# A change to a kernel

A Trainium2 kernel in raw Bass. Each change is traced through the code before it is run; then its result is given, and at the end why.

## The inputs

From the reference program:

~~~python
kernel_name = 'mk_adaln_ffn_d1_seqx_r4_5d8ffc'
~~~

The reference program's inputs, by name, type and shape:

~~~text
x: float32 [2, 1024, 256]
cond_2048: float32 [2, 512]
L0_cond_q_weight: float32 [256, 256]
L0_cond_k_weight: float32 [256, 256]
L0_cond_v_weight: float32 [256, 256]
L0_cond_w_weight: float32 [256, 256]
L0_cond_u_weight: float32 [256, 256]
L0_ffn_weight: float32 [256, 256]
L0_ffn_bias: float32 [256]
L0_ffn_delta_w: float32 [256, 8]
L0_ffn_delta_act: float32 [1]
~~~

## The kernel

This version passes the check below. Parts that the changes do not touch are left out, as marked.

~~~python
from contextlib import ExitStack
import math
import concourse.bass as bass
from concourse import mybir
ALU = mybir.AluOpType
ACT = mybir.ActivationFunctionType
AXIS_X = mybir.AxisListType.X
F32 = mybir.dt.float32
BF16 = mybir.dt.bfloat16
I32 = mybir.dt.int32
P = 128
BANK = 512
BANKS = 8
# ... lines 14 to 17 left out
DEMOD_EPS = 1e-8
QUANT_BLOCK = 32
# ... lines 20 to 23 left out
DELTA_BETA = 4.0
DELTA_RANGE = 0.5
def adaln_ffn_program(nc, x, cond, q_weight, k_weight, v_weight, w_weight, u_weight,
                      ffn_weight, ffn_bias, ffn_delta_w, ffn_delta_act, out):
    B, S, H = x.shape
    NH = 16
    D = H // NH
    SCALE = float(D) ** -0.5
    C = H // P
    KT = S // P
    PAIRS = B * C
    G = 4
    HALVES = P // (G * D)
    QH = S // BANK
    NB = H // QUANT_BLOCK
    SEG = len(Q_PART)
    STACK = SEG * D
    HEAD_W = 2 * D
    S_BUFS = 3
    P_BUFS = 4
    assert H % P == 0 and HALVES == 2 and QH == 2 and G * HEAD_W == P and STACK + 2 <= P
    STEPS = HALVES * QH * KT
    PIECES = [(k, j, 2) for k in range(STEPS - 1) for j in (0, 2)] + [(STEPS - 1, j, 1) for j in range(G)]
    NPIECES = len(PIECES)
    assert NPIECES % S_BUFS == 0 and STEPS % P_BUFS == 0
# ... lines 49 to 70 stand in the diff
            return ctx.enter_context(nc.sbuf_tensor(name, shape, dt))
        def sem(name):
            return ctx.enter_context(nc.semaphore(name))
        probs = sb("probs", [P, P_BUFS * G * BANK], F32)
        x_sb = probs[:, 0:B * KT * H].rearrange("p (b k h) -> p b k h", b=B, k=KT)
        w_raw = probs[:, B * KT * H:B * KT * H + 5 * C * H].rearrange("p (m c i) -> p m c i", m=5, c=C)
        attn_T = sb("attn_T", [P, PAIRS, S], F32)
        qk_f32 = attn_T[:, 0:2, :]
        qk_rest = attn_T[:, 2:4, :]
        xn_T = sb("xn_T", [P, C, B * S], F32)
        wqk_T = sb("wqk_T", [P, 2, C, H], F32)
# ... lines 82 to 84 left out
        ffn_w3 = sb("ffn_w3", [P, 3, C, H], BF16)
        styles = sb("styles", [P, B, 2 * H], F32)
        v_sb = sb("v_sb", [P, PAIRS, KT, P], F32)
        x_res = sb("x_res", [P, B, KT, H], F32)
        ffn_tmp = sb("ffn_tmp", [P, 4, C * H], F32)
        v_cur = sb("v_cur", [P, HALVES, KT, G, HEAD_W], F32)
        parts = sb("parts", [P, 2, 2, 3, S], BF16)
        parts_dram = nc.dram_tensor("parts_dram", [PAIRS, 2, 3, P, S], BF16, kind="Internal").ap()
        w_styled = parts[:].rearrange("p a m i s -> p (a m i s)").bitcast(F32)
# ... lines 94 to 110 stand in the diff
        ln = sb("ln", [P, 4, B * KT], F32)
        delta = sb("delta", [P, 2, C * NB + 1], F32)
        small = sb("small", [P, 5, 2, 2 * NB], F32)
        norms = sb("norms", [P, PAIRS], F32)
        bound = sb("bound", [PAIRS, 3, P], F32)
        wait_taker = sb("wait_taker", [P, 1], F32)
        block_pow2 = sb("block_pow2", [P, 2, 2, 2 * NB], F32)
        flag = sb("flag", [P, 1], I32)
# ... lines 119 to 121 left out
        ps = ctx.enter_context(nc.psum_tensor("ps", [P, BANKS, BANK], F32))
# ... lines 123 to 129 left out
        w_loaded, x_loaded, cond_loaded, ffn_loaded = (sem(n) for n in ("w_loaded", "x_loaded", "cond_loaded", "ffn_loaded"))
        qk_w_loaded, s2_loaded, x_b1_loaded = (sem(n) for n in ("qk_w_loaded", "s2_loaded", "x_b1_loaded"))
        parts_stored = [sem(f"parts_stored{i}") for i in range(PAIRS)]
        consts_made = sem("consts_made")
        x_styled = sem("x_styled")
        w_styled_done = sem("w_styled_done")
        squares_summed = sem("squares_summed")
        demod_eps = sem("demod_eps")
        demod_root = sem("demod_root")
        demod_done = sem("demod_done")
# ... lines 140 to 143 left out
        job_done = sem("job_done")
        evacuated = [sem(f"evacuated{i}") for i in range(BANKS)]
        split_done = sem("split_done")
        delta_ready = sem("delta_ready")
        delta_read = sem("delta_read")
        ffn_quantised = sem("ffn_quantised")
        squared = sem("squared")
# ... lines 151 to 153 left out
        flag_ready = sem("flag_ready")
        guard_rows = sem("guard_rows")
        stack_loaded = [sem(f"stack_loaded{i}") for i in range(HALVES)]
        v_ready = sem("v_ready")
# ... lines 158 to 160 left out
        chunk_read = sem("chunk_read")
# ... lines 162 to 168 left out
        attn_over = sem("attn_over")
        x_again = sem("x_again")
        x_biased = sem("x_biased")
        cond_ready = sem("cond_ready")
# ... lines 173 to 180 stand in the diff
        ffn_ready = sem("ffn_ready")
        y_ready = sem("y_ready")
        out_stored = [sem(f"out_stored{i}") for i in range(2)]
# ... lines 184 to 189 stand in the diff
        def wait_evacuated(engine, n):
            engine.wait_ge(evacuated[n % BANKS], n // BANKS + 1)
        block = ctx.enter_context(nc.Block())
        @block.sync
        def _(sp):
            for b in range(B):
                sp.dma_start(styles[:, b, :], cond[b:b + 1, :].partition_broadcast(P)).then_inc(cond_loaded, 16)
# ... lines 197 to 201 left out
            with nc.allow_non_contiguous_dma("a column of 128 style values per batch element and chunk"):
                for b in range(B):
                    for c in range(C):
                        sp.dma_start(s2_col[:, b * C + c:b * C + c + 1],
                                     cond[b, H + c * P:H + (c + 1) * P].rearrange("(p o) -> p o", o=1)).then_inc(s2_loaded, 16)
            sp.dma_start(ffn_tmp[:, 0, :].rearrange("p (c i) -> p c i", c=C),
                         ffn_weight.rearrange("(c p) i -> p c i", p=P)).then_inc(ffn_loaded, 16)
            sp.dma_start(delta[:, 0, 0:C * NB].rearrange("p (c n) -> p c n", c=C),
                         ffn_delta_w.rearrange("(c p) n -> p c n", p=P)).then_inc(ffn_loaded, 16)
# ... lines 211 to 222 stand in the diff
                    for s in range(SEG):
# ... lines 224 to 234 stand in the diff
                n = a * QH + qh
                sp.wait_ge(chunk_read, r * CHUNKS + n + 1 + 2)
                for j in range(G):
                    row = a * G * D + j * D
                    sp.dma_start(attn_T[row:row + D, r, qh * BANK:(qh + 1) * BANK],
                                 fin[j * HEAD_W:j * HEAD_W + D, 2 + n % 2, :]).then_inc(chunk_stored[n % 2], 16)
# ... lines 241 to 273 left out
        def _(pool):
            nc.gpsimd.memset(ident[:], 0.0).then_inc(pool_step, 1)
            nc.gpsimd.memset(head_ones[:], 1.0).then_inc(pool_step, 1)
            pool.wait_ge(pool_step, 2)
            nc.gpsimd.affine_select(out=ident[:], in_=ident[:], compare_op=ALU.not_equal, fill=1.0, base=0,
                                    pattern=[[-1, P]], channel_multiplier=1).then_inc(pool_step, 1)
            nc.gpsimd.affine_select(out=head_ones[:], in_=head_ones[:], compare_op=ALU.is_ge, fill=0.0, base=0,
                                    pattern=[[0, G], [-D, P // D]], channel_multiplier=1).then_inc(pool_step, 1)
            pool.wait_ge(pool_step, 4)
            nc.gpsimd.affine_select(out=head_ones[:], in_=head_ones[:], compare_op=ALU.is_ge, fill=0.0, base=D - 1,
# ... lines 284 to 314 stand in the diff
                    v_cur[:, a, :, :, 0:D],
                    v_sb[:, r, :, a * G * D:(a + 1) * G * D].rearrange("p k (j d) -> p k j d", j=G)).then_inc(v_ready, 1)
# ... lines 317 to 328 stand in the diff
                nc.gpsimd.tensor_tensor(x_res[:, b, :, :], x_res[:, b, :, :],
                                        bias_bc[:].unsqueeze(1).to_broadcast([P, KT, H]), ALU.add).then_inc(x_biased, 1)
            with pool.Fori(0, PAIRS - 1) as r:
                for a in range(HALVES):
                    pool.wait_ge(pv_done, P_BUFS + r * STEPS + (a + 1) * QH * KT)
                    stage_v(r + 1, a)
            pool.wait_ge(x_biased, B)
# ... lines 336 to 354 left out
                if w:
                    residual(2 * w - 2)
                    residual(2 * w - 1)
            residual(U - 2)
# ... lines 359 to 402 stand in the diff
                    evacuate(n, dst[:, b, :, :], ps[:, n % BANKS, :].rearrange("p (c o) -> p c o", c=C))
                for i in range(KT // 2):
                    n = job_v(b, i)
                    act.wait_ge(job_done, n + 1)
                    src = ps[:, n % BANKS, :].rearrange("p (k c o) -> p c k o", k=2, c=C)
                    for c in range(C):
                        ins = nc.scalar.activation(v_sb[:, b * C + c, 2 * i:2 * i + 2, :], src[:, c, :, :], ACT.Copy)
# ... lines 410 to 421 stand in the diff
                    if j == 0:
                        act.wait_ge(pv_done, r * STEPS + k + 1)
                    at = ((k % P_BUFS) * G + j) * BANK
                    bank = 2 * (i % S_BUFS)
                    nc.scalar.activation(probs[:, at:at + n * BANK],
                                         ps[:, bank:bank + n, :].rearrange("p a n -> p (a n)"),
                                         ACT.Exp, scale=SCALE).then_inc(exp_done, 1)
# ... lines 429 to 446 left out
        def _(dve):
            steps = [0]
            def step(ins):
                steps[0] += 1
                ins.then_inc(dve_step, 1)
                dve.wait_ge(dve_step, steps[0])
            def rsqrt(t, cols, root, value):
                v, y, z = t[:, 0, cols], t[:, 2, cols], t[:, 3, cols]
                dve.wait_ge(root, value)
                step(nc.vector.reciprocal(y, t[:, 1, cols]))
                step(nc.vector.tensor_tensor(z, y, y, ALU.mult))
# ... lines 458 to 464 stand in the diff
                                            styles[:, b, 0:H].unsqueeze(1).to_broadcast([P, 2, H]),
                                            ALU.mult).then_inc(x_styled, 1)
                for k in range(KT):
                    if k % 2 == 0:
                        dve.wait_ge(x_styled, b * KT // 2 + k // 2 + 1)
                    ins = nc.vector.bn_stats(bn6[:, b, k, :], x_sb[:, b, k, :])
                step(ins)
                for k in range(KT):
                    ins = nc.vector.bn_aggr(mean_var[:, b, k, :], bn6[:, b, k, :])
# ... lines 474 to 504 stand in the diff
                    for half in range(QH):
                        wait_evacuated(dve, job_qk(r, m, half))
                    if r >= 2 and m == 0:
                        dve.wait_ge(parts_stored[r - 2], 16)
                    full, rest = qk_f32[:, i % 2, :], qk_rest[:, i % 2, :]
# ... lines 510 to 523 stand in the diff
                    for i, v in enumerate(vals):
                        if len(issued) >= len(vals):
                            dve.wait_ge(dve_step, issued[-len(vals)])
                        steps[0] += 1
                        op(i, v).then_inc(dve_step, 1)
                        issued.append(steps[0])
                each(lambda i, v: nc.vector.tensor_scalar(v, v, FP4_MAX, -FP4_MAX, ALU.min, ALU.max))
                each(lambda i, v: nc.vector.tensor_scalar(magic[i].bitcast(I32), v.bitcast(I32), EXPONENT_MASK, None, ALU.bitwise_and))
                each(lambda i, v: nc.vector.tensor_scalar(magic[i], magic[i], 1.0, ROUND_MAGIC, ALU.max, ALU.mult))
                each(lambda i, v: nc.vector.tensor_tensor(v, v, magic[i], ALU.add))
                return issued[-len(vals):]
            def blocks(ap):
                return ap.rearrange("p (n i) -> p n i", i=QUANT_BLOCK)
            def spread(ap):
                return ap.unsqueeze(2).to_broadcast([P, 2 * NB, QUANT_BLOCK])
            def block_scales(srcs, two_to_d, pow2):
                n = len(srcs)
                for i, src in enumerate(srcs):
                    ins = nc.vector.tensor_reduce(small[:, 0, i, :], blocks(src), AXIS_X, ALU.max, apply_absolute_value=True)
                step(ins)
                step(nc.vector.tensor_scalar(small[:, 0, 0:n, :], small[:, 0, 0:n, :], TINY, None, ALU.max))
                step(nc.vector.tensor_scalar(small[:, 1, 0:n, :].bitcast(I32), small[:, 0, 0:n, :].bitcast(I32), EXPONENT_MASK,
                                             None, ALU.bitwise_and))
# ... lines 547 to 552 stand in the diff
            by_half = bound[:, 0, :].rearrange("r (m h n) -> r m h n", m=2, h=QH)
            longest = bound[:, 1, 0:P // 2].rearrange("r (m n) -> r m n", m=2)
            step(nc.vector.tensor_tensor(longest, by_half[:, :, 0, :], by_half[:, :, 1, :], ALU.max))
            step(nc.vector.tensor_tensor(bound[:, 2, 0:P // 4], longest[:, 0, :], longest[:, 1, :], ALU.mult))
# ... lines 557 to 573 stand in the diff
            def row_maxima(r, a):
                done = (r * HALVES + a)
                for m in range(G * KT):
                    dve.wait_ge(row_scores, done * G * KT + m + 1)
                    bank = 2 * (m % S_BUFS)
                    nc.vector.reduce_max(neg_max[:, 0, m:m + 1], ps[:, bank:bank + 2, :].rearrange("p a n -> p (a n)"),
                                         AXIS_X).then_inc(row_max, 1)
# ... lines 581 to 615 left out
                normalise(r, 1, 1)
            with dve.If(general == 1):
                row_maxima(0, 0)
            with dve.Fori(0, PAIRS - 1) as r:
# ... lines 620 to 632 stand in the diff
                dve.wait_ge(cond_ready, 2 * w + 2)
                if w >= 2:
                    dve.wait_ge(quant_ready, 2 * w - 2)
                block_scales([ps[:, n, :] for n in banks], d_act.unsqueeze(1).to_broadcast([P, 2, 2 * NB]), block_pow2[:, w % 2, :, :])
                for i, n in enumerate(banks):
                    nc.vector.tensor_tensor(blocks(e_val[:, i, :]), blocks(ps[:, n, :]), spread(small[:, 3, i, :]),
                                            ALU.mult).then_inc(cond_read, 1)
# ... lines 640 to 650 left out
        def _(pe):
            pe.wait_ge(consts_made, 1)
            pe.wait_ge(qk_w_loaded, 16 * 2)
            def turn_weight(n, w):
                free_bank(pe, n)
                for kc in range(C):
                    for oc in range(C):
# ... lines 658 to 666 stand in the diff
                        free_bank(pe, n)
                        pe.wait_ge(normed, b * KT + (half + 1) * KT // 2)
                        for t in range(KT // 2):
# ... lines 670 to 692 stand in the diff
                wait_evacuated(pe, job_wT(b, 0))
                for i in range(KT // 2):
                    n = job_v(b, i)
                    free_bank(pe, n)
                    for t in range(2):
                        at = b * S + (2 * i + t) * P
                        for kc in range(C):
                            ins = nc.tensor.matmul(ps[:, n % BANKS, t * H:(t + 1) * H], xn_T[:, kc, at:at + P],
# ... lines 701 to 703 left out
                free_bank(pe, n)
                wait_evacuated(pe, job_wT(b, 2))
                for kc in range(C):
                    for c in range(C):
                        ins = nc.tensor.matmul(ps[:, n % BANKS, kc * H:(kc + 1) * H],
# ... lines 709 to 725 stand in the diff
                wait_evacuated(pe, job_norm(r))
# ... lines 727 to 733 stand in the diff
            def row_maxima(r, a):
                done = r * HALVES + a
                pe.wait_ge(exp_done, S_BUFS + r * NPIECES + pieces_before[a * QH * KT])
                for m in range(G * KT):
                    j, t = divmod(m, KT)
                    pe.wait_ge(row_max, done * G * KT + m + 1)
                    for half in range(QH):
                        ins = nc.tensor.matmul(ps[:, 2 * (m % S_BUFS) + half, :], q_stack[0:STACK, a, j, t * P:(t + 1) * P],
# ... lines 742 to 760 left out
            def weighted_v(r, k):
# ... lines 762 to 767 left out
                for j in range(G):
                    at = ((k % P_BUFS) * G + j) * BANK
                    ins = nc.tensor.matmul(ps[j * HEAD_W:(j + 1) * HEAD_W, 2 * S_BUFS + qh, :], v_cur[:, a, kt, j, :],
# ... lines 771 to 785 left out
                    weighted_v(r, k)
            begin_group(0, 0)
            scores(0, 0)
# ... lines 789 to 801 stand in the diff
                for i in range(2):
                    for t in range(2):
                        b, k = divmod(4 * w + 2 * i + t, KT)
                        if k == 0:
                            for half in range(2):
                                pe.wait_ge(chunk_stored[half], ((b + 1) * C * CHUNKS // 2 + 1) * 16 * G)
                        o = ps[:, 2 * (w % 2) + i, t * H:(t + 1) * H]
                        for c in range(C):
                            at = b * S + k * P
                            nc.tensor.matmul(o, xn_T[:, c, at:at + P], w_skip[:, b, c, :], start=(c == 0), stop=False)
                        for c in range(C):
                            ins = nc.tensor.matmul(o, attn_T[:, b * C + c, k * P:(k + 1) * P], ww_T[:, b, c, :], start=False,
                                                   stop=(c == C - 1))
                    ins.then_inc(cond_ready, 1)
            def ffn_rows(u):
                pe.wait_ge(quant_ready, u + 1)
                if u >= 2:
                    pe.wait_ge(turned_copied, u - 1)
                o = ps[:, 4 + u % 2, 0:BANK // 2].bitcast(BF16)
                for i in range(2 * C):
# ... lines 822 to 828 stand in the diff
                pe.wait_ge(turned_copied, u + 1)
                for t in range(2):
                    for i in range(3):
                        for c in range(C):
                            ins = nc.tensor.matmul(ps[:, 6 + u % 2, t * H:(t + 1) * H],
# ... lines 834 to 860 left out
~~~

## The check

Each version is built for the chip and then run in the instruction-level simulator with its race detector on. The run must end, and the outputs must be finite and agree with the reference within bounds. A version can fail by a data race, a semaphore race, a deadlock, NaN or inf, wrong values, a read of memory that it has not written, or a refusal by the build. The simulator fills memory that was never written with NaN and refuses most reads of bytes that still belong to an earlier tile.

## Change 1, to the kernel above

~~~diff
--- before.py
+++ after.py
@@ -49,22 +49,31 @@
     U = B * KT // 2
     CHUNKS = HALVES * QH
     pieces_before = [sum(1 for q in PIECES if q[0] < k) for k in range(STEPS + 1)]
-    JOB_WT = 0
-    PER_QK = C * 2 + C * 2 * QH
-    PER_V = 3 + KT // 2 + 1 + C
+    order = [("wT_qk", 0), ("wT_qk", 1)]
+    order += [("xT", 0, kc, half) for kc in range(C) for half in range(2)]
+    order += [("qk", 0, m, half) for m in range(2) for half in range(QH)]
+    order += [("xT", 1, kc, half) for kc in range(C) for half in range(2)]
+    order += [("qk", r, m, half) for r in range(1, PAIRS) for m in range(2) for half in range(QH)]
+    order += [("norm", 0), ("norm", 1)]
+    for b in range(B):
+        order += [("wT", b, m) for m in range(3)] + [("v", b, i) for i in range(KT // 2)] + [("skip", b)]
+        if b == 0:
+            order += [("norm", 2), ("norm", 3), ("bound",), ("ffn",)]
+    job = {name: n for n, name in enumerate(order)}
+    assert B == 2 and C == 2
     def job_xT(b, kc, half):
-        return 2 + PER_QK * b + kc * 2 + half
+        return job["xT", b, kc, half]
     def job_qk(r, m, half):
-        return 2 + PER_QK * (r // C) + C * 2 + ((r % C) * 2 + m) * QH + half
+        return job["qk", r, m, half]
     def job_wT(b, m):
-        return 2 + PER_QK * B + PER_V * b + m
+        return job["wT", b, m]
     def job_v(b, i):
-        return job_wT(b, 3) + i
+        return job["v", b, i]
     def job_skip(b):
-        return job_v(b, KT // 2)
+        return job["skip", b]
     def job_norm(r):
-        return job_skip(r // C) + 1 + r % C
-    JOB_BOUND = 2 + (PER_QK + PER_V) * B
+        return job["norm", r]
+    JOB_BOUND, JOB_FFN = job["bound",], job["ffn",]
     ctx = ExitStack()
     with ctx:
         def sb(name, shape, dt):
@@ -94,17 +103,18 @@
         stacks = sb("stacks", [P, 2, HALVES * G * S // 2], F32)
         q_stack, k_stack = (stacks[:, m, :].bitcast(BF16).rearrange("p (a j t) -> p a j t", a=HALVES, j=G)
                             for m in range(2))
-        w_demod = stacks[:, 0, 0:B * 3 * C * H].rearrange("p (b m c i) -> p b m c i", b=B, m=3, c=C)
-        squares = stacks[:, 1, :].bitcast(BF16).rearrange("p (r m t) -> p r m t", r=PAIRS, m=2)
         fin = sb("fin", [P, 4, BANK], F32)
-        wu_T = fin[:, 0:2, :].rearrange("p b (c o) -> p b c o", c=C)
+        squares = fin[:].rearrange("p a n -> p (a n)").bitcast(BF16).rearrange("p (a m t) -> p a m t", a=2, m=2)
+        x_res_flat = x_res[:].rearrange("p b k h -> p (b k h)")
+        w_demod = x_res_flat[:, 0:B * 3 * C * H].rearrange("p (b m c i) -> p b m c i", b=B, m=3, c=C)
+        wu_T = x_res_flat[:, B * 3 * C * H:B * 4 * C * H].rearrange("p (b c o) -> p b c o", b=B, c=C)
         ident = sb("ident", [P, P], F32)
         ident_bf = sb("ident_bf", [P, P], BF16)
         head_ones = sb("head_ones", [P, G, P // D], BF16)
         ones_col = sb("ones_col", [P, 1], F32)
         bias_bc = sb("bias_bc", [P, H], F32)
         s2_col = sb("s2_col", [P, B * C], F32)
-        sumsq = sb("sumsq", [P, B, 5, C], F32)
+        sumsq = sb("sumsq", [P, 5, B, C], F32)
         demod = sb("demod", [P, 4, B * 5 * C], F32)
         bn6 = sb("bn6", [P, B, KT, 6], F32)
         mean_var = sb("mean_var", [P, B, KT, 2], F32)
@@ -173,8 +183,6 @@
         cond_read = sem("cond_read")
         rounded = sem("rounded")
         ffn_copied = sem("ffn_copied")
-        ffn_turned = sem("ffn_turned")
-        ffn_w_ready = sem("ffn_w_ready")
         quant_ready = sem("quant_ready")
         turned = sem("turned")
         turned_copied = sem("turned_copied")
@@ -184,6 +192,8 @@
         dve_step = sem("dve_step")
         pool_step = sem("pool_step")
         act_step = sem("act_step")
+        def demod_cols(stage):
+            return slice(0, 2 * B * C) if stage == 0 else slice(2 * B * C, 5 * B * C)
         def free_bank(pe, n):
             if n >= BANKS:
                 pe.wait_ge(evacuated[n % BANKS], n // BANKS)
@@ -211,12 +221,6 @@
             sp.dma_start(delta[:, 0, C * NB:C * NB + 1],
                          ffn_delta_act.rearrange("(o n) -> o n", o=1).partition_broadcast(P)).then_inc(ffn_loaded, 16)
             sp.dma_start(bias_bc[:], ffn_bias.rearrange("(o n) -> o n", o=1).partition_broadcast(P)).then_inc(ffn_loaded, 16)
-            for r in range(PAIRS):
-                sp.wait_ge(split_done, 2 * (r + 1))
-                sp.dma_start(parts_dram[r].rearrange("m i p s -> p (m i) s"),
-                             parts[:, r % 2, :, :, :].rearrange("p m i s -> p (m i) s")).then_inc(parts_stored[r], 16)
-            for b in range(B):
-                sp.dma_start(x_res[:, b, :, :], x[b].rearrange("(p k) h -> p k h", k=KT)).then_inc(x_again, 16)
             def load_stacks(r, a):
                 for m, which in ((0, Q_PART), (1, K_PART)):
                     stack = q_stack if m == 0 else k_stack
@@ -224,11 +228,22 @@
                         sp.dma_start(stack[s * D:(s + 1) * D, a, :, :],
                                      parts_dram[r, m, which[s], a * G * D:(a + 1) * G * D, :].rearrange("(j d) t -> d j t", j=G)
                                      ).then_inc(stack_loaded[a], 16)
-            for r in range(PAIRS):
+            def store_parts(r):
+                sp.wait_ge(split_done, 2 * (r + 1))
+                sp.dma_start(parts_dram[r].rearrange("m i p s -> p (m i) s"),
+                             parts[:, r % 2, :, :, :].rearrange("p m i s -> p (m i) s")).then_inc(parts_stored[r], 16)
+            store_parts(0)
+            sp.wait_ge(parts_stored[0], 16)
+            load_stacks(0, 0)
+            store_parts(1)
+            load_stacks(0, 1)
+            store_parts(2)
+            store_parts(3)
+            wait_evacuated(sp, job_skip(B - 1))
+            for b in range(B):
+                sp.dma_start(x_res[:, b, :, :], x[b].rearrange("(p k) h -> p k h", k=KT)).then_inc(x_again, 16)
+            for r in range(1, PAIRS):
                 sp.wait_ge(parts_stored[r], 16)
-            wait_evacuated(sp, job_norm(PAIRS - 1))
-            load_stacks(0, 0)
-            load_stacks(0, 1)
             sp.wait_ge(flag_ready, 1)
             general = sp.value_load(flag[0:1, 0:1], min_val=0, max_val=1)
             def store_chunks(r, a, qh):
@@ -284,31 +299,39 @@
                                     pattern=[[0, G], [D, P // D]], channel_multiplier=-1)
             nc.gpsimd.memset(ones_col[:], 1.0)
             nc.gpsimd.tensor_copy(ident_bf[:], ident[:]).then_inc(consts_made, 1)
+            pool.wait_ge(consts_made, 1)
+            nc.gpsimd.memset(q_stack[STACK:STACK + 2, :, :, :], 0.0).then_inc(guard_rows, 1)
+            pool.wait_ge(guard_rows, 1)
+            nc.gpsimd.memset(k_stack[STACK:STACK + 2, :, :, :], 1.0).then_inc(guard_rows, 1)
+            pool.wait_ge(guard_rows, 2)
             pool.wait_ge(cond_loaded, 16 * B)
             pool.wait_ge(qk_w_loaded, 16 * 2)
-            pool.wait_ge(w_loaded, 16 * 3)
-            for b in range(B):
-                at = b * 5 * C * H
-                for m0, m1, s in ((0, 3, 0), (3, 5, H)):
+            for m0, m1, s in ((0, 2, 0), (2, 3, 0), (3, 5, H)):
+                if m0 == 2:
+                    pool.wait_ge(w_loaded, 16 * 3)
+                for b in range(B):
                     n = (m1 - m0) * C
+                    at = b * 5 * C * H
                     nc.gpsimd.tensor_tensor(
                         w_styled[:, at + m0 * C * H:at + m1 * C * H].rearrange("p (n i) -> p n i", n=n),
                         w_raw[:, m0:m1, :, :].rearrange("p m c i -> p (m c) i"),
                         styles[:, b, s:s + H].unsqueeze(1).to_broadcast([P, n, H]), ALU.mult).then_inc(w_styled_done, 1)
+            nc.gpsimd.memset(v_cur[:], 1.0).then_inc(pool_step, 1)
+            pool.wait_ge(pool_step, 5)
+            pool.wait_ge(demod_done, 2)
             for b in range(B):
-                pool.wait_ge(demod_done, b + 1)
                 for m in range(3):
                     for c in range(C):
-                        i = (b * 5 + 2 + m) * C + c
+                        i = ((2 + m) * B + b) * C + c
                         nc.gpsimd.tensor_scalar(w_demod[:, b, m, c, :], w_raw[:, 2 + m, c, :], demod[:, 2, i:i + 1], None,
                                                 ALU.mult).then_inc(w_demod_done, 1)
-            nc.gpsimd.memset(v_cur[:], 1.0).then_inc(pool_step, 1)
-            pool.wait_ge(pool_step, 5)
             for r in range(PAIRS):
                 for m in range(2):
                     for half in range(QH):
                         wait_evacuated(pool, job_qk(r, m, half))
-                    nc.gpsimd.tensor_tensor(squares[:, r, m, :], parts[:, r % 2, m, 0, :], parts[:, r % 2, m, 0, :],
+                    if r >= 2 and m == 0:
+                        wait_evacuated(pool, job_norm(r - 2))
+                    nc.gpsimd.tensor_tensor(squares[:, r % 2, m, :], parts[:, r % 2, m, 0, :], parts[:, r % 2, m, 0, :],
                                             ALU.mult).then_inc(squared, 1)
             def stage_v(r, a):
                 nc.gpsimd.tensor_copy(
@@ -317,12 +340,6 @@
             wait_evacuated(pool, job_v(0, KT // 2 - 1))
             stage_v(0, 0)
             stage_v(0, 1)
-            wait_evacuated(pool, job_norm(PAIRS - 1))
-            pool.wait_ge(v_ready, 2)
-            nc.gpsimd.memset(q_stack[STACK:STACK + 2, :, :, :], 0.0).then_inc(guard_rows, 1)
-            pool.wait_ge(guard_rows, 1)
-            nc.gpsimd.memset(k_stack[STACK:STACK + 2, :, :, :], 1.0).then_inc(guard_rows, 1)
-            pool.wait_ge(guard_rows, 2)
             pool.wait_ge(ffn_loaded, 64)
             pool.wait_ge(x_again, 16 * B)
             for b in range(B):
@@ -359,44 +376,64 @@
             residual(U - 1)
         @block.scalar
         def _(act):
-            for b in range(B):
-                for m in range(5):
-                    act.wait_ge(w_styled_done, 2 * b + (1 if m < 3 else 2))
-                    for c in range(C):
-                        at = ((b * 5 + m) * C + c) * H
-                        nc.scalar.activation(w_styled[:, at:at + H], w_styled[:, at:at + H], ACT.Square,
-                                             accum_out=sumsq[:, b, m, c:c + 1]).then_inc(squares_summed, 1)
-                act.wait_ge(demod_eps, b + 1)
-                n = 5 * C
-                nc.scalar.activation(demod[:, 1, b * n:(b + 1) * n], demod[:, 0, b * n:(b + 1) * n], ACT.Sqrt).then_inc(demod_root, 1)
+            def root_of_variance(b):
                 act.wait_ge(var_ready, b + 1)
                 nc.scalar.activation(ln[:, 1, b * KT:(b + 1) * KT], ln[:, 0, b * KT:(b + 1) * KT], ACT.Sqrt).then_inc(var_root, 1)
+            def sum_squares(stage):
+                for m in (0, 1) if stage == 0 else (2, 3, 4):
+                    for b in range(B):
+                        act.wait_ge(w_styled_done, B * max(0, min(m - 1, 2)) + b + 1)
+                        for c in range(C):
+                            at = ((b * 5 + m) * C + c) * H
+                            nc.scalar.activation(w_styled[:, at:at + H], w_styled[:, at:at + H], ACT.Square,
+                                                 accum_out=sumsq[:, m, b, c:c + 1]).then_inc(squares_summed, 1)
+            def root_of_squares(stage):
+                act.wait_ge(demod_eps, stage + 1)
+                cols = demod_cols(stage)
+                nc.scalar.activation(demod[:, 1, cols], demod[:, 0, cols], ACT.Sqrt).then_inc(demod_root, 1)
+            root_of_variance(0)
+            sum_squares(0)
+            root_of_squares(0)
             def evacuate(n, dst, src, **kw):
                 act.wait_ge(job_done, n + 1)
                 nc.scalar.activation(dst, src, ACT.Copy, **kw).then_inc(evacuated[n % BANKS], 1)
             for m in range(2):
-                evacuate(JOB_WT + m, wqk_T[:, m, :, :], ps[:, JOB_WT + m, :].rearrange("p (c o) -> p c o", c=C))
-            for b in range(B):
+                evacuate(job["wT_qk", m], wqk_T[:, m, :, :], ps[:, job["wT_qk", m], :].rearrange("p (c o) -> p c o", c=C))
+            def turn_x(b, halves):
                 for kc in range(C):
-                    n = job_xT(b, kc, 0)
-                    evacuate(n, xn_T[:, kc, b * S:b * S + BANK], ps[:, n % BANKS, :])
-                for c in range(C):
-                    r = b * C + c
-                    if r >= 2:
-                        act.wait_ge(parts_stored[r - 2], 16)
-                        act.wait_ge(squared, 2 * (r - 1))
-                    for m in range(2):
-                        i = 2 * r + m
-                        if i >= 2:
-                            act.wait_ge(split_done, i - 1)
-                        d = (b * 5 + m) * C + c
-                        for half in range(QH):
-                            n = job_qk(r, m, half)
-                            act.wait_ge(job_done, n + 1)
-                            sl = slice(half * BANK, (half + 1) * BANK)
-                            nc.scalar.activation(qk_f32[:, i % 2, sl], ps[:, n % BANKS, :], ACT.Copy, scale=demod[:, 2, d:d + 1])
-                            nc.scalar.activation(parts[:, r % 2, m, 0, sl], ps[:, n % BANKS, :], ACT.Copy,
-                                                 scale=demod[:, 2, d:d + 1]).then_inc(evacuated[n % BANKS], 1)
+                    for half in halves:
+                        n = job_xT(b, kc, half)
+                        at = b * S + half * BANK
+                        evacuate(n, xn_T[:, kc, at:at + BANK], ps[:, n % BANKS, :])
+            def evacuate_qk(r):
+                if r >= 2:
+                    act.wait_ge(parts_stored[r - 2], 16)
+                    act.wait_ge(squared, 2 * (r - 1))
+                for m in range(2):
+                    i = 2 * r + m
+                    if i >= 2:
+                        act.wait_ge(split_done, i - 1)
+                    d = (m * B + r // C) * C + r % C
+                    for half in range(QH):
+                        n = job_qk(r, m, half)
+                        act.wait_ge(job_done, n + 1)
+                        sl = slice(half * BANK, (half + 1) * BANK)
+                        nc.scalar.activation(qk_f32[:, i % 2, sl], ps[:, n % BANKS, :], ACT.Copy, scale=demod[:, 2, d:d + 1])
+                        nc.scalar.activation(parts[:, r % 2, m, 0, sl], ps[:, n % BANKS, :], ACT.Copy,
+                                             scale=demod[:, 2, d:d + 1]).then_inc(evacuated[n % BANKS], 1)
+            turn_x(0, (0,))
+            act.wait_ge(demod_done, 1)
+            root_of_variance(1)
+            sum_squares(1)
+            root_of_squares(1)
+            evacuate_qk(0)
+            turn_x(1, (0, 1))
+            for r in range(1, PAIRS):
+                evacuate_qk(r)
+            act.wait_ge(ffn_loaded, 64)
+            nc.scalar.activation(delta[:, 1, :], delta[:, 0, :], ACT.Tanh, scale=DELTA_BETA).then_inc(act_step, 1)
+            act.wait_ge(act_step, 1)
+            nc.scalar.activation(delta[:, 0, :], delta[:, 1, :], ACT.Exp, scale=DELTA_RANGE * math.log(2.0)).then_inc(delta_ready, 1)
             for b in range(B):
                 for m, dst in enumerate((wv_T, ww_T, wu_T)):
                     n = job_wT(b, m)
@@ -410,12 +447,7 @@
                     ins.then_inc(evacuated[n % BANKS], 1)
                 n = job_skip(b)
                 evacuate(n, w_skip[:, b, :, :], ps[:, n % BANKS, :].rearrange("p (c o) -> p c o", c=C))
-            act.wait_ge(ffn_loaded, 64)
-            nc.scalar.activation(delta[:, 1, :], delta[:, 0, :], ACT.Tanh, scale=DELTA_BETA).then_inc(act_step, 1)
-            act.wait_ge(act_step, 1)
-            nc.scalar.activation(delta[:, 0, :], delta[:, 1, :], ACT.Exp, scale=DELTA_RANGE * math.log(2.0)).then_inc(delta_ready, 1)
             act.sem_inc(exp_done, S_BUFS)
-            act.wait_ge(flag_ready, 1)
             def pair(r):
                 for i, (k, j, n) in enumerate(PIECES):
                     act.wait_ge(scores_ready, r * NPIECES + i + 1)
@@ -458,7 +490,7 @@
                 step(nc.vector.tensor_tensor(z, z, v, ALU.mult))
                 step(nc.vector.tensor_scalar(z, z, -0.5, 1.5, ALU.mult, ALU.add))
                 return nc.vector.tensor_tensor(y, y, z, ALU.mult)
-            def layer_norm(b, between):
+            def layer_norm(b):
                 dve.wait_ge(x_loaded if b == 0 else x_b1_loaded, 16)
                 for k in range(0, KT, 2):
                     nc.vector.tensor_tensor(x_sb[:, b, k:k + 2, :], x_sb[:, b, k:k + 2, :],
@@ -474,31 +506,37 @@
                 step(ins)
                 cols = slice(b * KT, (b + 1) * KT)
                 nc.vector.tensor_scalar(ln[:, 0, cols], mean_var[:, b, :, 1], LN_EPS, None, ALU.add).then_inc(var_ready, 1)
-                between()
                 dve.wait_ge(var_ready, b + 1)
                 step(rsqrt(ln, cols, var_root, b + 1))
                 for k in range(KT):
                     nc.vector.tensor_scalar(x_sb[:, b, k, :], x_sb[:, b, k, :], mean_var[:, b, k, 0:1],
                                             ln[:, 2, b * KT + k:b * KT + k + 1], ALU.subtract, ALU.mult).then_inc(normed, 1)
-            def demodulation(b):
-                n = 5 * C
-                cols = slice(b * n, (b + 1) * n)
-                dve.wait_ge(squares_summed, (b + 1) * n)
-                nc.vector.tensor_scalar(demod[:, 0, cols], sumsq[:, b, :, :].rearrange("p m c -> p (m c)"), DEMOD_EPS, None,
+            def demodulation(stage):
+                cols = demod_cols(stage)
+                dve.wait_ge(squares_summed, cols.stop)
+                nc.vector.tensor_scalar(demod[:, 0, cols], sumsq[:].rearrange("p m b c -> p (m b c)")[:, cols], DEMOD_EPS, None,
                                         ALU.add).then_inc(demod_eps, 1)
-                dve.wait_ge(demod_eps, b + 1)
-                step(rsqrt(demod, cols, demod_root, b + 1))
+                dve.wait_ge(demod_eps, stage + 1)
+                if stage == 0:
+                    rsqrt(demod, cols, demod_root, 1).then_inc(demod_done, 1)
+                    return
+                step(rsqrt(demod, cols, demod_root, 2))
                 dve.wait_ge(s2_loaded, 16 * B * C)
-                v_demod = demod[:, 2, b * n + 2 * C:b * n + 3 * C]
-                nc.vector.tensor_tensor(v_demod, v_demod, s2_col[:, b * C:(b + 1) * C], ALU.mult).then_inc(demod_done, 1)
+                v_demod = demod[:, 2, 2 * B * C:3 * B * C]
+                nc.vector.tensor_tensor(v_demod, v_demod, s2_col[:], ALU.mult).then_inc(demod_done, 1)
             dve.wait_ge(cond_loaded, 16 * B)
-            layer_norm(0, lambda: demodulation(0))
-            layer_norm(1, lambda: demodulation(1))
-            def turn_x(b):
-                for kc in range(C):
-                    n = job_xT(b, kc, 1)
-                    dve.wait_ge(job_done, n + 1)
-                    nc.vector.tensor_copy(xn_T[:, kc, b * S + BANK:(b + 1) * S], ps[:, n % BANKS, :]).then_inc(evacuated[n % BANKS], 1)
+            layer_norm(0)
+            demodulation(0)
+            for kc in range(C):
+                n = job_xT(0, kc, 1)
+                dve.wait_ge(job_done, n + 1)
+                nc.vector.tensor_copy(xn_T[:, kc, BANK:S], ps[:, n % BANKS, :]).then_inc(evacuated[n % BANKS], 1)
+            layer_norm(1)
+            demodulation(1)
+            def longest_rows(r):
+                n = job_norm(r)
+                dve.wait_ge(job_done, n + 1)
+                nc.vector.reduce_max(norms[:, r:r + 1], ps[:, n % BANKS, :], AXIS_X).then_inc(evacuated[n % BANKS], 1)
             def split(r):
                 for m in range(2):
                     i = 2 * r + m
@@ -510,14 +548,10 @@
                     step(nc.vector.tensor_tensor(rest, full, parts[:, r % 2, m, 0, :], ALU.subtract))
                     step(nc.vector.tensor_copy(parts[:, r % 2, m, 1, :], rest))
                     nc.vector.tensor_tensor(parts[:, r % 2, m, 2, :], rest, parts[:, r % 2, m, 1, :], ALU.subtract).then_inc(split_done, 1)
-            for b in range(B):
-                turn_x(b)
-                for c in range(C):
-                    split(b * C + c)
             for r in range(PAIRS):
-                n = job_norm(r)
-                dve.wait_ge(job_done, n + 1)
-                nc.vector.reduce_max(norms[:, r:r + 1], ps[:, n % BANKS, :], AXIS_X).then_inc(evacuated[n % BANKS], 1)
+                split(r)
+            longest_rows(0)
+            longest_rows(1)
             def round_fp4(vals, magic):
                 issued = []
                 def each(op):
@@ -547,6 +581,18 @@
                 step(nc.vector.tensor_scalar(pow2, small[:, 1, 0:n, :], 0.25, None, ALU.mult))
                 step(nc.vector.tensor_tensor(small[:, 2, 0:n, :], pow2, two_to_d, ALU.mult))
                 step(nc.vector.reciprocal(small[:, 3, 0:n, :], small[:, 2, 0:n, :]))
+            d_act = delta[:, 0, C * NB:C * NB + 1]
+            w_flat, t0, t1, t2 = (ffn_tmp[:, i, :] for i in range(4))
+            dve.wait_ge(delta_ready, 1)
+            block_scales([w_flat], delta[:, 0, 0:C * NB].unsqueeze(1), block_pow2[:, 0, 0:1, :])
+            step(nc.vector.tensor_tensor(blocks(t0), blocks(w_flat), spread(small[:, 3, 0, :]), ALU.mult))
+            step(nc.vector.tensor_scalar(small[:, 4, 0, :], small[:, 2, 0, :], d_act, None, ALU.mult))
+            round_fp4([t0], [t1])
+            dve.wait_ge(dve_step, steps[0])
+            step(nc.vector.tensor_tensor(t0, t0, t1, ALU.subtract))
+            nc.vector.tensor_tensor(blocks(t2), blocks(t0), spread(small[:, 4, 0, :]), ALU.mult).then_inc(ffn_quantised, 1)
+            longest_rows(2)
+            longest_rows(3)
             dve.wait_ge(job_done, JOB_BOUND + 1)
             nb = JOB_BOUND % BANKS
             step(nc.vector.tensor_copy(bound[:, 0, :], ps[0:PAIRS, nb, 0:P]))
@@ -557,17 +603,16 @@
             step(nc.vector.tensor_scalar(bound[:, 0, 0:P // 4], bound[:, 2, 0:P // 4], (SAFE_SCORE / SCALE) ** 2, None, ALU.is_le))
             nc.vector.reduce_sum(bound[:, 1, 0:1], bound[:, 0, 0:P // 4], AXIS_X).then_inc(bound_ok, 1)
             dve.wait_ge(count_done, 1)
-            nc.vector.tensor_scalar(flag[0:1, :], ps[0:1, nb, P:P + 1], PAIRS * P // 4 - 0.5, None, ALU.is_lt).then_inc(flag_ready, 1)
-            d_act = delta[:, 0, C * NB:C * NB + 1]
-            w_flat, t0, t1, t2 = (ffn_tmp[:, i, :] for i in range(4))
-            dve.wait_ge(delta_ready, 1)
-            block_scales([w_flat], delta[:, 0, 0:C * NB].unsqueeze(1), block_pow2[:, 0, 0:1, :])
-            step(nc.vector.tensor_tensor(blocks(t0), blocks(w_flat), spread(small[:, 3, 0, :]), ALU.mult))
-            step(nc.vector.tensor_scalar(small[:, 4, 0, :], small[:, 2, 0, :], d_act, None, ALU.mult))
-            round_fp4([t0], [t1])
-            dve.wait_ge(dve_step, steps[0])
-            step(nc.vector.tensor_tensor(t0, t0, t1, ALU.subtract))
-            nc.vector.tensor_tensor(blocks(t2), blocks(t0), spread(small[:, 4, 0, :]), ALU.mult).then_inc(ffn_quantised, 1)
+            nc.vector.tensor_copy(bound[0:1, 1, 1:2], ps[0:1, nb, P:P + 1]).then_inc(evacuated[nb], 1)
+            wait_evacuated(dve, JOB_BOUND)
+            nc.vector.tensor_scalar(flag[0:1, :], bound[0:1, 1, 1:2], PAIRS * P // 4 - 0.5, None, ALU.is_lt).then_inc(flag_ready, 1)
+            dve.wait_ge(job_done, JOB_FFN + 1)
+            w_ps = ps[:, JOB_FFN % BANKS, :]
+            f = [ffn_w3[:, i, :, :].rearrange("p c o -> p (c o)") for i in range(3)]
+            step(nc.vector.tensor_copy(f[0], w_ps))
+            step(nc.vector.tensor_tensor(t1, w_ps, f[0], ALU.subtract))
+            step(nc.vector.tensor_copy(f[1], t1))
+            nc.vector.tensor_tensor(f[2], t1, f[1], ALU.subtract).then_inc(evacuated[JOB_FFN % BANKS], 1)
             dve.wait_ge(flag_ready, 1)
             general = dve.value_load(flag[0:1, 0:1], min_val=0, max_val=1)
             base = steps[0]
@@ -620,13 +665,6 @@
                 pair(r, False)
             pair(PAIRS - 1, True)
             steps[0] += PAIRS * CHUNKS * 2
-            dve.wait_ge(ffn_turned, 1)
-            w_ps = ps[:, 6, :]
-            f = [ffn_w3[:, i, :, :].rearrange("p c o -> p (c o)") for i in range(3)]
-            step(nc.vector.tensor_copy(f[0], w_ps))
-            step(nc.vector.tensor_tensor(t1, w_ps, f[0], ALU.subtract))
-            step(nc.vector.tensor_copy(f[1], t1))
-            nc.vector.tensor_tensor(f[2], t1, f[1], ALU.subtract).then_inc(ffn_w_ready, 1)
             def quantise_rows(w):
                 us = [2 * w, 2 * w + 1]
                 banks = [2 * (w % 2), 2 * (w % 2) + 1]
@@ -658,9 +696,7 @@
                         at = (kc * C + oc) * P
                         ins = nc.tensor.transpose(ps[:, n % BANKS, at:at + P], w[:, oc, kc * P:(kc + 1) * P], ident[:])
                 ins.then_inc(job_done, 1)
-            for m in range(2):
-                turn_weight(JOB_WT + m, w_raw[:, m, :, :])
-            for b in range(B):
+            def turn_x(b):
                 for kc in range(C):
                     for half in range(2):
                         n = job_xT(b, kc, half)
@@ -670,23 +706,32 @@
                             ins = nc.tensor.transpose(ps[:, n % BANKS, t * P:(t + 1) * P],
                                                       x_sb[:, b, half * KT // 2 + t, kc * P:(kc + 1) * P], ident[:])
                         ins.then_inc(job_done, 1)
+            def project_qk(r):
+                b, c = divmod(r, C)
                 for kc in range(C):
                     for half in range(2):
                         wait_evacuated(pe, job_xT(b, kc, half))
-                if b == 0:
-                    for m in range(2):
-                        wait_evacuated(pe, JOB_WT + m)
-                for c in range(C):
-                    for m in range(2):
-                        for half in range(QH):
-                            n = job_qk(b * C + c, m, half)
-                            free_bank(pe, n)
-                            at = b * S + half * BANK
-                            for kc in range(C):
-                                ins = nc.tensor.matmul(ps[:, n % BANKS, :], wqk_T[:, m, kc, c * P:(c + 1) * P],
-                                                       xn_T[:, kc, at:at + BANK], start=(kc == 0), stop=(kc == C - 1))
-                            ins.then_inc(job_done, 1)
-            for b in range(B):
+                for m in range(2):
+                    wait_evacuated(pe, job["wT_qk", m])
+                    for half in range(QH):
+                        n = job_qk(r, m, half)
+                        free_bank(pe, n)
+                        at = b * S + half * BANK
+                        for kc in range(C):
+                            ins = nc.tensor.matmul(ps[:, n % BANKS, :], wqk_T[:, m, kc, c * P:(c + 1) * P],
+                                                   xn_T[:, kc, at:at + BANK], start=(kc == 0), stop=(kc == C - 1))
+                        ins.then_inc(job_done, 1)
+            def square_lengths(r):
+                n = job_norm(r)
+                free_bank(pe, n)
+                pe.wait_ge(squared, 2 * (r + 1))
+                for m in range(2):
+                    for half in range(QH):
+                        at = (m * QH + half) * (P // 4)
+                        ins = nc.tensor.matmul(ps[at:at + P // 4, n % BANKS, :], head_ones[:].rearrange("p a n -> p (a n)"),
+                                               squares[:, r % 2, m, half * BANK:(half + 1) * BANK], start=True, stop=True)
+                ins.then_inc(job_done, 1)
+            def project_v(b):
                 pe.wait_ge(w_demod_done, (b + 1) * 3 * C)
                 for m in range(3):
                     turn_weight(job_wT(b, m), w_demod[:, b, m, :, :])
@@ -709,17 +754,18 @@
                                                w_demod[:, b, 0, c, kc * P:(kc + 1) * P], wu_T[:, b, c, :],
                                                start=(c == 0), stop=(c == C - 1))
                 ins.then_inc(job_done, 1)
-                for c in range(C):
-                    r = b * C + c
-                    n = job_norm(r)
-                    free_bank(pe, n)
-                    pe.wait_ge(squared, 2 * (r + 1))
-                    for m in range(2):
-                        for half in range(QH):
-                            at = (m * QH + half) * (P // 4)
-                            ins = nc.tensor.matmul(ps[at:at + P // 4, n % BANKS, :], head_ones[:].rearrange("p a n -> p (a n)"),
-                                                   squares[:, r, m, half * BANK:(half + 1) * BANK], start=True, stop=True)
-                    ins.then_inc(job_done, 1)
+            for m in range(2):
+                turn_weight(job["wT_qk", m], w_raw[:, m, :, :])
+            turn_x(0)
+            project_qk(0)
+            turn_x(1)
+            for r in range(1, PAIRS):
+                project_qk(r)
+            square_lengths(0)
+            square_lengths(1)
+            project_v(0)
+            square_lengths(2)
+            square_lengths(3)
             free_bank(pe, JOB_BOUND)
             nb = JOB_BOUND % BANKS
             for r in range(PAIRS):
@@ -727,7 +773,12 @@
             nc.tensor.transpose(ps[0:PAIRS, nb, 0:P], norms[:], ident[:]).then_inc(job_done, 1)
             pe.wait_ge(bound_ok, 1)
             nc.tensor.matmul(ps[0:1, nb, P:P + 1], ones_col[0:PAIRS, :], bound[:, 1, 0:1], start=True, stop=True).then_inc(count_done, 1)
+            pe.wait_ge(ffn_quantised, 1)
+            turn_weight(JOB_FFN, ffn_tmp[:, 3, :].rearrange("p (c i) -> p c i", c=C))
+            project_v(1)
             pe.wait_ge(flag_ready, 1)
+            for n in range(len(order) - BANKS, len(order)):
+                wait_evacuated(pe, n)
             general = pe.value_load(flag[0:1, 0:1], min_val=0, max_val=1)
             pe.wait_ge(guard_rows, 2)
             pe.sem_inc(pv_done, P_BUFS)
@@ -789,13 +840,6 @@
             with pe.Fori(0, PAIRS - 1) as r:
                 pair(r, False)
             pair(PAIRS - 1, True)
-            pe.wait_ge(ffn_quantised, 1)
-            pe.wait_ge(chunk_read, 2 + PAIRS * CHUNKS - 1)
-            for kc in range(C):
-                for oc in range(C):
-                    at = oc * H + kc * P
-                    ins = nc.tensor.transpose(ps[:, 6, (kc * C + oc) * P:(kc * C + oc + 1) * P], ffn_tmp[:, 3, at:at + P], ident[:])
-            ins.then_inc(ffn_turned, 1)
             def cond_rows(w):
                 if w >= 2:
                     pe.wait_ge(cond_read, 2 * w - 2)
@@ -822,7 +866,6 @@
                     ins = nc.tensor.transpose(o[:, i * P:(i + 1) * P], e_q[:, u % 4, i * P:(i + 1) * P], ident_bf[:])
                 ins.then_inc(turned, 1)
                 if u == 0:
-                    pe.wait_ge(ffn_w_ready, 1)
                     pe.wait_ge(chunk_read, 2 + PAIRS * CHUNKS)
                 if u >= 2:
                     pe.wait_ge(ffn_copied, u - 1)
~~~

### Trace

1. The hunks in order.
 - Job numbers come from `order`/`job`.
 - `squares` moves to `fin` (two slots); `w_demod` and `wu_T` move to `x_res`; `sumsq` becomes [P,5,B,C].
 - `ffn_turned` and `ffn_w_ready` go; `demod_cols` arrives.
 - SP interleaves `store_parts` with `load_stacks(0, a)`, and loads `x_res` after `job_skip(1)`.
 - Pool sets guard rows early, styles weights in six operations, and recycles `squares`.
 - ACT splits the demodulation into two stages, takes both halves of x[1], moves `delta` earlier and loses its `flag_ready` wait.
 - DVE is reordered; BOUND and FFN become evacuated jobs.
 - PE is regrouped, waits for the last eight jobs, and the FFN tail block with its `chunk_read` wait goes.

2. Job numbers, with B=2, C=2, KT=8, PAIRS=4, S=1024, H=256. wT_qk is 0-1, xT0 2-5, qk0 6-9, xT1 10-13, qk1-3 14-25, norm0/1 26-27, wT0 28-30, v0 31-34, skip0 35, norm2/3 36-37, bound 38, ffn 39, wT1 40-42, v1 43-46, skip1 47. PE calls `turn_weight` twice, `turn_x(0)`, `project_qk(0)`, `turn_x(1)`, `project_qk(1..3)`, two `square_lengths`, `project_v(0)`, two more, bound, FFN, `project_v(1)`. One `job_done` increment per job gives the same order, so `job_done >= n+1` names the right job.

3. Can increments of one `evacuated` semaphore come out of order across engines? Bank 3 has jobs 3 (DVE), 11 and 19 (ACT), 27 (DVE). `free_bank` makes PE wait for the previous one before producing the next. Bank 6 holds 6, 14, 22, 30, 38, 46; job 38 brings it to 5, and job 46 waits for 5. Bank 7 holds 39, then 47, likewise. Ordered.

4. Moved buffers, sizes. `fin` is 4·512·4 = 8192 B, or 4096 bf16 = 2·2·1024. `x_res` is 4096 floats; `w_demod` takes 3072 and `wu_T` 1024. Exact fits.

5. Does `x_res` get reloaded while PE reads it? SP waits `wait_evacuated(sp, job_skip(B - 1))`, evacuated[7] >= 6. Job 47 is PE's last reader of `w_demod` and `wu_T`, and the Trainium skill's TensorE page states that matmuls complete in program order. Pool's and ACT's writes were waited for by PE through `w_demod_done` and `evacuated`. Closed.

6. `squares`: Pool for r=2 waits job 26 evacuated, r=3 waits job 27, so PE has read the slot. Is that a cycle? Job 26 needs squared >= 2. Its evacuation on DVE follows split(3), which needs `evacuate_qk(3)`, which needs squared >= 4. Pool delivers four from r=0,1 without a norm wait. No cycle. DVE writes `fin` only in attention, after PE is past the norms.

7. Styled weights. Pool increments 1,2 (m 0-1), 3,4 (m 2), 5,6 (m 3-4). ACT waits `B * max(0, min(m - 1, 2)) + b + 1`: m=0,1 gives 1,2; m=2 gives 3,4; m=3,4 gives 5,6. Matches.
 `squares_summed` reaches 8 in stage 0 (cols.stop 8), then 20. The flat order m,b,c agrees with `d = (m*B + r//C)*C + r%C`, with `((2+m)*B+b)*C+c`, and with v columns 8:12 against `s2_col`.

8. Can stage 1 overtake stage 0's unwaited `demod_done` increment? ACT waits `demod_done, 1` before `root_of_variance(1)`, and DVE's layer_norm(1) waits `var_root` 2. Increment 1 therefore precedes increment 2. ACT reads columns 0-7 while DVE later writes 8-19: disjoint.

9. `parts` aliases `w_styled` (5120 of 6144 floats). ACT's first write into `parts` is `evacuate_qk(0)`, after `root_of_squares(1)`, which waits `demod_eps` 2, which follows squares_summed 20. All Square operations have completed.

10. Startup cycle check. ACT: variance root 0, squares 0, root, jobs 0,1,2,4, then demod_done 1. DVE: norm 0, demodulation 0, jobs 3,5, norm 1 (needs ACT's root 1), demodulation 1. PE reaches job 5 with normed 8 only. ACT then does root 1 and squares 1; Pool's later styling needs only loads. Pool's `w_demod` precedes squares and needs demod_done 2, available before `evacuate_qk(2)` waits on squared. No cycle.

11. Middle section. DVE does longest_rows(0),(1), then delta_ready; ACT gives it before job 28. Job 34 reuses bank 2, freed by longest_rows(0). Norm2 needs squared 6, possible after job 26. Bound, bound_ok, count_done, then ffn_quantised (already issued), job 39, project_v(1). Each engine's sequence advances, and nothing there waits for SP's `x_again`.

12. BOUND and FFN operands. The count is copied from PSUM to `bound[0:1, 1, 1:2]`; the old contents of that column were read in the stepped multiply. `wait_evacuated(dve, JOB_BOUND)` orders the copy before the flag comparison. The FFN operations use one PSUM input each and fp32 or bf16 SBUF outputs, legal for VectorE. f[0], t1 and f[1] are stepped; the last increments evacuated[7] to 5, awaited by PE through `free_bank` of job 47, hence before `ffn_w3` is read.

13. Stacks. `parts_stored[0]` is awaited before `load_stacks(0,0)`, and (0,1) reads the same DRAM record. Guard rows start at STACK, loads end at STACK, so they are disjoint. `squares` and `w_demod` no longer live there. PE waits guard_rows 2.

14. Removed waits. ACT's first exp waits `scores_ready`, which PE raises after `flag_ready` and after jobs 40-47 are evacuated, so PSUM banks and the `probs` aliases are free. At the tail, `cond_rows(0)` writes banks 0-1, whose exp readers finished before the last `weighted_v`. Bank 6 keeps `chunk_read, 2 + PAIRS * CHUNKS`. DVE's quantisation waits `cond_ready`, later than the removed `ffn_turned` point. Pool's dropped `v_ready, 2` made Pool wait for its two `stage_v` copies before the guard-row memsets, which now come ahead of those copies.
 Any alias in the omitted allocations (82-84, 119-121) is not shown.

15. Weighing: no race, cycle or misindex was found. The riskiest new access is the `x_res` storage shared by `w_demod`, `wu_T` and the reload, closed by `wait_evacuated(sp, job_skip(B - 1))`. The forecast is that the version passes.

Verdict before the run: it passes the check (chance of passing: 86 in 100).

### Result

The version passed the check.

## Why change 1 passed

A near version deadlocked:

~~~text
DeadlockException: Deadlock detected!
simulate(): machine quiescent with 28 timeline(s) still parked — deadlock:
  core 0 I-103: parked on SemWait { wait: SyncWait { sync_type: semaphore, id: 130, ant_name: Some("evacuated7"), wait_mode: sem_ge_imm, wait_value: Some(6), wait_reg: None }, receive_overhead_ns: 0 }
  core 0 I-1727: parked on SemWait { wait: SyncWait { sync_type: semaphore, id: 146, ant_name: Some("pv_done"), wait_mode: sem_ge_reg, wait_value: None, wait_reg: Some("DVE_tmp_1724") }, receive_overhead_ns: 7 }
[cut]
~~~

From that version to this one:

~~~diff
--- before.py
+++ after.py
@@ -604,5 +604,7 @@
             nc.vector.reduce_sum(bound[:, 1, 0:1], bound[:, 0, 0:P // 4], AXIS_X).then_inc(bound_ok, 1)
             dve.wait_ge(count_done, 1)
-            nc.vector.tensor_scalar(flag[0:1, :], ps[0:1, nb, P:P + 1], PAIRS * P // 4 - 0.5, None, ALU.is_lt).then_inc(flag_ready, 1)
+            nc.vector.tensor_copy(bound[0:1, 1, 1:2], ps[0:1, nb, P:P + 1]).then_inc(evacuated[nb], 1)
+            wait_evacuated(dve, JOB_BOUND)
+            nc.vector.tensor_scalar(flag[0:1, :], bound[0:1, 1, 1:2], PAIRS * P // 4 - 0.5, None, ALU.is_lt).then_inc(flag_ready, 1)
             dve.wait_ge(job_done, JOB_FFN + 1)
             w_ps = ps[:, JOB_FFN % BANKS, :]
~~~

The easiest place to break is PSUM bank 6, which `order` gives to jobs 6, 14, 22, 30, 38 and 46. Job 38 is `JOB_BOUND`. `free_bank` makes PE wait for `evacuated[6] >= 46 // 8 = 5` before job 46, the last v job of batch element 1. Jobs 6, 14, 22 and 30 supply only four increments. The fifth comes from `nc.vector.tensor_copy(bound[0:1, 1, 1:2], ps[0:1, nb, P:P + 1]).then_inc(evacuated[nb], 1)`. DVE issues it after `count_done`, the last PE write to that bank for this job. DVE then waits for it before the flag comparison reads the copied value.

The near version compared the flag straight from PSUM and incremented only `flag_ready`. PE would stop before job 46, so job 47 is never made or evacuated. That explains the printed wait on `evacuated7` for 6: SP's `wait_evacuated(sp, job_skip(B - 1))` needs 47 // 8 + 1 = 6. PE also never reaches `pe.sem_inc(pv_done, P_BUFS)`, which agrees with the parked `pv_done` wait. The wait on `evacuated6` is not in the uncut part of the message, so PE's stopping point is likely, inferred from the code.

The deciding rule comes from the code: every job must increment its bank's semaphore once before the bank is reused.

The trace in hindsight. The forecast was right. Step 3 decided it: "job 38 brings it to 5, and job 46 waits for 5" recounts correctly, and step 12 quotes the copy and the wait behind it. Step 15 instead named the `x_res` storage as riskiest.

No step's conclusion is false, but two details slip. Step 3's list for bank 3 stops at job 27; jobs 35 and 43 also use it. Step 12 says that the FFN operations use one PSUM input each; only the first two read `w_ps`, and the last two, on `t1` and `f[1]`, read no PSUM. They remain legal.

Step 6 on who writes `fin`, and step 14 on the exp readers and `scores_ready`, rest partly on left-out lines. So does step 14's remark on hidden aliases. The pass settles these doubts for the simulator; a chip run is not run.

To carry over. When a job joins a numbered bank rotation, count the increments each bank's semaphore receives before its next reuse, and check that the new job supplies one, after the last access to its bank.
